# A change to a kernel

A Trainium2 kernel in raw Bass. Each change is traced through the code before it is run; then its result is given, and at the end why.

## The inputs

From the reference program:

~~~python
kernel_name = 'mk_audio_tower_d2_tok_audfeat768_r4_2b9d48'
~~~

The reference program's inputs, by name, type and shape:

~~~text
x: float32 [64, 256, 192]
L0_tok_w: float32 [192, 192]
L0_attn_time_decay: float32 [192]
L0_attn_time_first: float32 [192]
L0_attn_time_mix_k: float32 [1, 1, 192]
L0_attn_time_mix_v: float32 [1, 1, 192]
L0_attn_time_mix_r: float32 [1, 1, 192]
L0_attn_Wk: float32 [192, 192]
L0_attn_Wv: float32 [192, 192]
L0_attn_Wr: float32 [192, 192]
L0_attn_Wo: float32 [192, 192]
L0_ffn_in_weight: float32 [768, 192]
L0_ffn_in_bias: float32 [768]
L0_ffn_out_weight: float32 [768, 192]
L1_attn_Wq: float32 [192, 192]
L1_attn_Wk: float32 [192, 192]
L1_attn_bk: float32 [192]
L1_attn_Wv: float32 [192, 192]
L1_attn_bv: float32 [192]
L1_attn_gq: float32 [192]
L1_attn_gk: float32 [192]
L1_attn_Wo: float32 [192, 192]
L1_attn_bo: float32 [192]
L1_ffn_router_w: float32 [8, 192]
L1_ffn_w1: float32 [8, 192, 768]
L1_ffn_b1: float32 [8, 768]
L1_ffn_w2: float32 [8, 768, 192]
L1_ffn_b2: float32 [8, 192]
~~~

## The kernel

This version passes the check below. Parts that the changes do not touch are left out, as marked.

~~~python
from contextlib import ExitStack
import concourse.bass as bass
from concourse import mybir
ALU = mybir.AluOpType
ACT = mybir.ActivationFunctionType
AX = mybir.AxisListType
F32 = mybir.dt.float32
F32R = mybir.dt.float32r
BF16 = mybir.dt.bfloat16
U32 = mybir.dt.uint32
I32 = mybir.dt.int32
P = 128
EPS = 1e-5
STATE_FLOOR = -1e38
Z_CAP = 60.0
class Chain:
    def __init__(self, engine, sem, per_round):
        self.engine, self.sem, self.per_round = engine, sem, per_round
    def begin(self, r, n=0):
        self.base, self.n = r * self.per_round, n
    def link(self, ins, alone=None):
        self.n += 1
        ins.then_inc(self.sem, 1)
        self.engine.wait_ge(self.sem, self.base + self.n)
        if alone:
            alone(self.engine)
    def end(self):
        assert self.n == self.per_round, (self.n, self.per_round)
def build_tower(nc, a, out):
    NB, T2, C = a["x"].shape
    T = T2 // 2
    F = a["L0_ffn_upT"].shape[1]
    E = a["L1_ffn_routerT"].shape[1]
    HEADS, HD = 12, C // 12
    KC, CL = 2, C - P
    G = 4
    NG = NB // G
    N = G * T
    FM = F // P
    HJ, HC = 4, HEADS // 4
    ET = 512
    ES = ET // P
    REGION = NB * T + ET
    NF, EH = NB * T * 2 // ET, ET // 2
    NT = NF + E - 1
    MAXT = NB * T // ET
    HB, LB = 2, 4
    CH = 128
    INFO = 8
    ROW = INFO + C + CL
    assert T == P and N == 512 and 2 * CL == P and NT > 2 * LB
    rows_in = nc.dram_tensor("expert_rows_in", (E * REGION + ET, ROW), F32).ap()
    total = out.rearrange("b p c -> (b p) c")
    b1_columns = nc.dram_tensor("b1_columns", (E * P, FM), F32).ap()
    with ExitStack() as ctx:
        def sb(name, shape, dt=F32):
            return ctx.enter_context(nc.sbuf_tensor(name, shape, dt))
        ps = ctx.enter_context(nc.psum_tensor("ps", [P, 8, 512], F32))
# ... lines 59 to 65 left out
        def sg(name, shape, dt=F32):
            return towers.enter_context(nc.sbuf_tensor(name, shape, dt))
        before = sg("before", [P, P], BF16)
# ... lines 69 to 109 left out
        def flat(n):
            return buf[n][:, :]
        def steps(n):
            return buf[n][:, :].rearrange("p (s t) -> p s t", t=T)
# ... lines 114 to 121 left out
        hB = sg("hB", [P, G, C])
# ... lines 123 to 140 left out
        shiftR = sg("shiftR", [P, G])
        qk = sg("qk", [P, G, 2, C])
        v_s = sg("v_s", [P, G, C])
        stats_qk = sg("stats_qk", [P, 2 * G, 6])
        mv_qk = sg("mv_qk", [P, 2 * G, 2])
        rstd_qk = sg("rstd_qk", [P, 2 * G])
        shift_qk = sg("shift_qk", [P, 2 * G])
        qpad = sg("qpad", [P, G, HEADS, 32])
        kpad = sg("kpad", [P, G, HEADS, 32])
        qT = sg("qT", [P, 2, HC * P])
        kT = sg("kT", [P, G, HC * P])
        probs = sg("probs", [P, 2, HEADS, P])
        hid = sg("hid", [P, FM, N])
        nmax = sg("nmax", [P, G, HJ, HC])
        psums = sg("psums", [P, G, HEADS])
        rsums = sg("rsums", [P, G, HEADS])
        vpad = sg("vpad", [P, 2, HEADS // 2, 96])
        oT = sg("oT", [P, 2, 2, P])
        top8 = sg("top8", [P, G, 8])
# ... lines 160 to 207 left out
        def ring(depth, name, shape, dt=F32):
            return [sb(f"{name}{b}", shape, dt) for b in range(depth)]
# ... lines 210 to 226 left out
        names = """tok_in weights_in passed gaps_zeroed ident_ready pool_consts dve_consts
# ... lines 228 to 231 left out
            oproj_psum h_kept hB_ready
            b_stats b_rstd b_hn b_hT_psum b_hT up_psum hid_ready down_psum hC_ready
            c_stats c_rstd c_hn c_hT_psum c_hT
            res_ready qkv_psum qkv_out qk_stats qk_rstd q_norm k_norm kT_psum kT_ready qT_psum qT_ready
            scores_psum max_ready exp_ready vpad_ready oT_psum oT_ready aproj_psum hF_ready h_stored
            r_stats r_rstd r_hn r_hT_psum r_hT r_twice
# ... lines 238 to 244 left out
        S = {n: ctx.enter_context(nc.semaphore(n)) for n in names}
        e_w1 = [ctx.enter_context(nc.semaphore(f"e_w1_{b}")) for b in range(HB)]
        e_w2 = [ctx.enter_context(nc.semaphore(f"e_w2_{b}")) for b in range(HB)]
        e_bias = [ctx.enter_context(nc.semaphore(f"e_bias{b}")) for b in range(LB)]
        N_LOADS, SP_LOADS = 38, 29
        W1_LOADS, BIAS_LOADS = 3, 2
        e_rows_in = [ctx.enter_context(nc.semaphore(f"e_rows_in{b}")) for b in range(LB)]
        block = ctx.enter_context(nc.Block())
        def stand_alone(engine):
            engine.sem_inc(S["passed"], 1)
        def queries_bank(t):
            return ps[:, 7 if t == 0 else 3, 0:HC * P]
        def stages(i):
            if isinstance(i, int):
                return [i - n if 0 <= i - n < NG else None for n in range(-1, 5)]
            return [i - n for n in range(-1, 5)]
        def rounds(engine, round_):
            for i in range(-1, 5):
                round_(i)
            with engine.Fori(5, NG - 1) as i:
                round_(i)
            for i in range(NG - 1, NG + 4):
                round_(i)
        def expert_steps(engine, step, first):
            for j in range(first, LB):
                step((j // LB, j % LB))
            whole = (NF - 2) // LB
            with engine.Fori(1, whole) as i:
                for u in range(LB):
                    step((i, u))
            for j in range(whole * LB, NT + 1):
                step((j // LB, j % LB))
        def shift(t, d):
            i, u = t
            i, u = i + (u + d) // LB, (u + d) % LB
            if isinstance(i, int) and not 0 <= LB * i + u < NT:
                return None
            return (i, u)
        def number(t):
            return LB * t[0] + t[1]
        def uses(t):
            return (LB // HB) * t[0] + t[1] // HB + 1
        def at_least(t, n):
            return not isinstance(t[0], int) or number(t) >= n
        def subtiles(t):
            return ES if not isinstance(t[0], int) or number(t) < NF else ES // 2
        def rows_of(t):
            return subtiles(t) * P
        def added(t, d):
            j = number(t) + d + 1
            if not isinstance(t[0], int):
                return 16 * ES * j
            return 16 * (ES * min(j, NF) + ES // 2 * max(j - NF, 0))
        def chunked(w, ap):
            return [(w[:, 0], ap[0:P]), (w[:, 1], ap[CL:C])]
        def row(ap):
            return ap.rearrange("(o n) -> o n", o=1)
# ... lines 302 to 345 left out
            def load_x(g):
                sp.wait_ge(S["a_stats"], g)
                sp.dma_start(xt[:, :, :], x_view[:, bass.ds(g * G, G), :]).then_inc(S["x_loaded"], 16)
            total_view = total.rearrange("(b p) c -> p b c", p=T)
            def store_h(g):
                sp.wait_ge(S["hF_ready"], G * (g + 1))
                sp.dma_start(total_view[:, bass.ds(g * G, G), :], resC[:, :, :]).then_inc(S["h_stored"], 16)
            def keep_h(g):
                sp.wait_ge(S["a_stats"], g + 1)
                if not isinstance(g, int) or g > 0:
                    sp.wait_ge(S["hB_ready"], g)
                sp.dma_start(hA_kept[:, :, :], hA[:, :, :]).then_inc(S["h_kept"], 16)
# ... lines 358 to 426 left out
        def _(pe):
            def transposes(src, bank):
                for t in range(G):
                    for k in range(KC):
                        last = nc.tensor.transpose(ps[:, bank + k, t * T:(t + 1) * T],
                                                   src[:, t, k * CL:k * CL + P], ident[:, :])
                return last
            def rest(n):
                return slice(CL * (1 - n), CL * (1 - n) + CL)
# ... lines 436 to 446 left out
                def o(n, t):
                    return ps[:, bank + n, t * C:(t + 1) * C]
                def x(n, t, k):
                    at = k * N + (2 * n + t) * T
                    return xT[:, at:at + T]
# ... lines 452 to 457 left out
            def a_delta(g):
                pe.wait_ge(S["x_diffed"], g + 1)
                if isinstance(g, int) and g == 0:
                    pe.wait_ge(S["ident_ready"], 1)
                if not isinstance(g, int) or g > 0:
                    pe.wait_ge(S["v_ready"], g)
                transposes(xt, 0).then_inc(S["dT_psum"], 1)
            def a_scores(g):
                pe.wait_ge(S["dT_ready"], g + 1)
                if isinstance(g, int) and g == 0:
                    pe.wait_ge(S["tok_in"], 16 * KC)
                tokens_out(0, dT, w_tok).then_inc(S["tok_psum"], 1)
            def expert_biases():
                pe.wait_ge(S["b1_in"], 16)
                nc.tensor.transpose(ps[0:P, 7, 0:E * FM], b1_rows,
                                    ident[0:E * FM, 0:E * FM]).then_inc(S["b1_psum"], 1)
            def a_hidden(g):
                if isinstance(g, int) and g == 0:
                    expert_biases()
                pe.wait_ge(S["a_hn"], g + 1)
                if not isinstance(g, int) or g > 0:
                    pe.wait_ge(S["hB_ready"], g)
                transposes(hnA, 0).then_inc(S["a_hT_psum"], 1)
            def a_r(g):
                if isinstance(g, int) and g == 0:
                    pe.wait_ge(S["weights_in"], 16 * N_LOADS)
                    pe.wait_ge(S["pool_consts"], 1)
                    pe.wait_ge(S["dve_consts"], 1)
                    pe.wait_ge(S["b1_ready"], 1)
                pe.wait_ge(S["xr_ready"], g + 1)
                channels_out(0, w_r, xr).then_inc(S["r_psum"], 1)
            def a_k(g):
                pe.wait_ge(S["xk_ready"], g + 1)
                pe.wait_ge(S["tanh_r_ready"], g + 1)
                channels_out(0, w_k, xk).then_inc(S["k_psum"], 1)
            def a_v(g):
                pe.wait_ge(S["xv_ready"], g + 1)
                pe.wait_ge(S["k_ready"], g + 1)
                channels_out(0, w_v, xv).then_inc(S["v_psum"], 1)
            def a_project(g, ga):
                pe.wait_ge(S["sy_ready"], g + 1)
                if ga is not None:
                    pe.wait_ge(S["tanh_ready"], ga + 1)
                tokens_out(0, sy, w_o).then_inc(S["oproj_psum"], 1)
            def b_transposes(g):
                pe.wait_ge(S["b_hn"], g + 1)
                if not isinstance(g, int) or g > 1:
                    pe.wait_ge(S["hF_ready"], G * (g - 1))
                transposes(hnB, 2).then_inc(S["b_hT_psum"], 1)
            def c_transposes(g):
                pe.wait_ge(S["c_hn"], g + 1)
                if not isinstance(g, int) or g > 0:
                    pe.wait_ge(S["exp_ready"], 2 * G * g - 1)
                transposes(hnC, 4).then_inc(S["c_hT_psum"], 1)
            def r_transposes(g, gc):
                pe.wait_ge(S["r_hn"], g + 1)
                if gc is not None:
                    pe.wait_ge(S["qkv_out"], G * gc + G)
                transposes(hnR, 4).then_inc(S["r_hT_psum"], 1)
# ... lines 517 to 528 left out
            def b_mlp_down(g, ts):
                pe.wait_ge(S["hid_ready"], FM * g + FM)
                for t in ts:
                    for m in range(FM):
                        last = nc.tensor.matmul(ps[:, 2 + t // 2, (t % 2) * C:(t % 2 + 1) * C],
                                                hid[:, m, t * T:(t + 1) * T], w_down[:, m, :],
                                                start=(m == 0), stop=(m == FM - 1))
                if t == G - 1:
                    last.then_inc(S["down_psum"], 1)
            def c_qkv(g, ts):
                pe.wait_ge(S["c_hT"], g + 1)
                half = C + C // 2
                def o(t, n):
                    return ps[:, 4 + 2 * (t % 2) + n, 0:half]
                for t in ts:
                    if t == 1 and (not isinstance(g, int) or g > 0):
# ... lines 545 to 547 left out
                    for n in range(2):
                        nc.tensor.matmul(o(t, n), hTC[:, n, t * T:(t + 1) * T], w_qkv[:, n, n, :],
                                         start=True, stop=False)
                    nc.tensor.matmul(o(t, 0)[:, C:half], ones_bf[:, :], b_qkv[:, 0:C // 2], start=False, stop=False)
                    nc.tensor.matmul(o(t, 1), ones_bf[:, :], b_qkv[:, C // 2:2 * C], start=False, stop=False)
                for t in ts:
                    for n in range(2):
                        last = nc.tensor.matmul(o(t, n), hTC[rest(n), 1 - n, t * T:(t + 1) * T],
                                                w_qkv[rest(n), 1 - n, n, :], start=False, stop=True)
                    last.then_inc(S["qkv_psum"], 1)
            def heads_transposed(bank, src, t):
                for c in range(HC):
                    last = nc.tensor.transpose(ps[:, bank, c * P:(c + 1) * P],
                                               src[:, t, HJ * c:HJ * c + HJ, :].rearrange("p h d -> p (h d)"),
                                               ident[:, :])
                return last
            def counts(groups):
                pe.wait_ge(S["base_ready"], groups)
                nc.tensor.matmul(ps[:, 7, 0:E], ones_bf[:, :], run_bf[:, :],
                                 start=True, stop=True).then_inc(S["counts_psum"], 1)
            def c_keys(g, gr):
                if gr is not None:
                    pe.wait_ge(S["slots_ready"], gr + 1)
                pe.wait_ge(S["k_norm"], g + 1)
                if isinstance(gr, int) and gr == NG - 2:
                    counts(gr + 1)
                    pe.wait_ge(S["pads_ready"], 1)
                for t in range(G):
                    heads_transposed(4 + t, kpad, t).then_inc(S["kT_psum"], 1)
            def c_queries(g, t, gb=None):
                if t == 0:
                    pe.wait_ge(S["q_norm"], g + 1)
                    pe.wait_ge(S["kT_ready"], G * g + G)
                else:
                    pe.wait_ge(S["qT_ready"], G * g + t)
                    if gb is not None:
                        pe.wait_ge(S["hC_ready"], gb + 1)
                heads_transposed(7 if t == 0 else 3, qpad, t).then_inc(S["qT_psum"], 1)
            def c_scores(g, t, half):
                if half == 0:
                    pe.wait_ge(S["qT_ready"], G * g + t + 1)
                if t == 0:
                    pe.wait_ge(S["kT_ready"], G * g + G)
                else:
                    pe.wait_ge(S["exp_ready"], 2 * (G * g + t - 1) + half + 1)
                for c in range(HC):
                    for j in (2 * half, 2 * half + 1):
                        rows, heads = slice(32 * j, 32 * j + 32), slice(c * P, (c + 1) * P)
                        last = nc.tensor.matmul(ps[:, 4 + j, heads], kT[rows, t, heads], qT[rows, t % 2, heads],
                                                start=True, stop=True)
                last.then_inc(S["scores_psum"], 1)
            def c_values(g, t, gb):
                pe.wait_ge(S["vpad_ready"], G * g + t + 1)
                if t == 0 and gb is not None:
                    pe.wait_ge(S["hC_ready"], gb + 1)
                if t > 0:
                    pe.wait_ge(S["oT_ready"], G * g + t)
                for pairs in (range(0, 4), range(4, HEADS // 2)):
                    for odd in range(2):
                        for n in pairs:
                            rows = 32 * (n % 4)
                            last = nc.tensor.matmul(ps[rows:rows + 32, 2, n // 4 * P:(n // 4 + 1) * P],
                                                    vpad[:, t % 2, n, 32 * odd:32 * odd + 32],
                                                    probs[:, t % 2, 2 * n + odd, :],
                                                    start=(odd == 0), stop=(odd == 1))
                last.then_inc(S["oT_psum"], 1)
            def c_project(g, t):
                pe.wait_ge(S["oT_ready"], G * g + t + 1)
                if t == 0:
                    pe.wait_ge(S["qT_ready"], G * g + G)
                else:
                    pe.wait_ge(S["hF_ready"], G * g + t)
                for c, rows in enumerate((P, C - P + 1)):
                    last = nc.tensor.matmul(ps[:, 3, 0:C], oT[0:rows, t % 2, c, :], w_ao[0:rows, c, :],
                                            start=(c == 0), stop=(c == 1))
                last.then_inc(S["aproj_psum"], 1)
            def r_logits(g):
                pe.wait_ge(S["r_hT"], g + 1)
                for k, rows in enumerate((slice(0, P), rest(0))):
                    for t in range(G):
                        last = nc.tensor.matmul(ps[:, 6, t * E:(t + 1) * E], hTC[rows, k, t * T:(t + 1) * T],
                                                w_router[rows, k, :], start=(k == 0 and t == 0),
                                                stop=(k == KC - 1 and t == G - 1))
                last.then_inc(S["logits_psum"], 1)
            def r_places(g):
# ... lines 633 to 635 left out
                def all_of(ap, n):
                    return ap.rearrange("p (o e) -> p o e", o=1).to_broadcast([P, n, E])
                place3 = ps[:, 7, 0:G * E].rearrange("p (t e) -> p t e", e=E)
                nc.tensor.matmul(place3, before[:, :], picked[:, :, :], start=True, stop=False)
                nc.tensor.matmul(place3, ones_bf[:, :], all_of(run_bf[:, :], G), start=False, stop=False)
                for t in range(G - 1):
                    last = nc.tensor.matmul(place3[:, t + 1:G, :], ones_bf[:, :], all_of(picked[:, t, :], G - 1 - t),
                                            start=False, stop=(t == G - 2))
                last.then_inc(S["place_psum"], 1)
            def round_(i):
                gn, ga, gb, gc, gr, _ = stages(i)
                if gr is not None: c_queries(gr, 3, gc)
                if ga is not None: a_k(ga)
                if gr is not None: c_values(gr, 1, gc)
                if gr is not None: c_scores(gr, 3, 0)
                if gr is not None: c_project(gr, 0)
                if gr is not None: c_scores(gr, 3, 1)
                if gr is not None: c_project(gr, 1)
                if gr is not None: c_values(gr, 2, gc)
                if ga is not None: a_v(ga)
                if gc is not None: c_transposes(gc)
                if gr is not None: c_project(gr, 2)
                if gc is not None: c_qkv(gc, (0, 1))
                if gr is not None: c_values(gr, 3, gc)
                if gn is not None: a_delta(gn)
                if gr is not None: c_project(gr, 3)
                if gc is not None: c_qkv(gc, (2, 3))
                if gb is not None: b_transposes(gb)
                if gn is not None: a_scores(gn)
                if gb is not None: b_mlp_up(gb, 0)
                if gr is not None: r_transposes(gr, gc)
                if gb is not None: b_mlp_up(gb, 1)
                if gr is not None: r_logits(gr)
                if gb is not None: b_mlp_up(gb, 2)
                if gb is not None: b_mlp_up(gb, 3)
                if gr is not None: r_places(gr)
                if gb is not None: b_mlp_up(gb, 4)
                if gb is not None: b_mlp_up(gb, 5)
                if gc is not None: c_keys(gc, gr)
                if gb is not None: b_mlp_down(gb, (0,))
                if gb is not None: b_mlp_down(gb, (1,))
                if gc is not None: c_queries(gc, 0)
                if gb is not None: b_mlp_down(gb, (2,))
                if gc is not None: c_scores(gc, 0, 0)
                if gc is not None: c_scores(gc, 0, 1)
                if gb is not None: b_mlp_down(gb, (3,))
                if ga is not None: a_project(ga, gn)
                if gc is not None: c_queries(gc, 1, gb)
                if gc is not None: c_scores(gc, 1, 0)
                if gn is not None: a_hidden(gn)
                if gc is not None: c_scores(gc, 1, 1)
                if gc is not None: c_queries(gc, 2, gb)
                if gc is not None: c_values(gc, 0, gb)
                if gc is not None: c_scores(gc, 2, 0)
                if gn is not None: a_r(gn)
                if gc is not None: c_scores(gc, 2, 1)
            rounds(pe, round_)
            pe.wait_ge(S["slots_ready"], NG)
            counts(NG)
            def e_transposes(t):
                j, u = number(t), t[1]
                pe.wait_ge(e_rows_in[u], (t[0] + 1) * 16)
                if at_least(t, 1):
                    pe.wait_ge(S["x_low"], j)
                    pe.wait_ge(S["e_hid"], FM * (j - 1) + 4)
                for s in range(subtiles(t)):
                    for k in range(2):
                        last = nc.tensor.transpose(ps[:, 2 + k, s * P:(s + 1) * P],
                                                   ex[u][:, s, INFO + k * CH:INFO + (k + 1) * CH], ident[:, :])
                last.then_inc(S["e_xT_psum"], 1)
            def e_up(t):
# ... lines 707 to 712 left out
                for m in range(FM):
# ... lines 714 to 719 left out
                    for n, (w, x) in enumerate(terms):
                        last = nc.tensor.matmul(ps[:, m % 4, 0:n_rows], w, x, start=(n == 0), stop=(n == len(terms) - 1))
                    last.then_inc(S["e_up_psum"], 1)
            def e_down(t):
# ... lines 724 to 737 left out
            def e_step(t):
                if shift(t, 1):
                    e_up(shift(t, 1))
                if shift(t, 2):
                    e_transposes(shift(t, 2))
                if shift(t, 0):
                    e_down(t)
            expert_steps(pe, e_step, -2)
        @block.scalar
        def _(act):
            def two(bank, rows, cols):
                return ps[0:rows, bank:bank + 2, 0:cols]
            def normalise(dst, src, scale, bias, ts):
                for n, t in enumerate(ts):
                    last = nc.scalar.activation(dst(n), src(n), ACT.Identity, bias=bias[:, t:t + 1],
                                                scale=scale[:, t:t + 1])
                return last
            def ln_out(g, name, dst, src, scale, bias):
                act.wait_ge(S[f"{name}_rstd"], g + 1)
                normalise(lambda t: dst[:, t, :], lambda t: src[:, t, :], scale, bias,
                          range(G)).then_inc(S[f"{name}_hn"], 1)
            def r_out(g):
                if not isinstance(g, int) or g > 0:
                    act.wait_ge(S["scattered"], 16 * 2 * G * g)
                ln_out(g, "r", hnR, resC, rstdR, shiftR)
            def c_residual(g):
                act.wait_ge(S["c_rstd"], g + 1)
                if not isinstance(g, int) or g > 0:
                    act.wait_ge(S["r_hn"], g)
                    act.wait_ge(S["h_stored"], 16 * g)
                normalise(lambda t: resC[:, t, :], lambda t: hC[:, t, :], twiceC, shiftC,
                          range(G)).then_inc(S["res_ready"], 1)
            def heads(ap):
                return ap.rearrange("p (h d) -> p h d", d=HD)
            def c_k_norm(g):
                act.wait_ge(S["qk_rstd"], g + 1)
                normalise(lambda t: kpad[:, t, :, 0:HD], lambda t: heads(qk[:, t, 1, :]), rstd_qk, shift_qk,
                          range(1, 2 * G, 2)).then_inc(S["k_norm"], 1)
            def c_q_norm(g):
                act.wait_ge(S["qk_rstd"], g + 1)
                normalise(lambda t: qpad[:, t, :, 0:HD], lambda t: heads(qk[:, t, 0, :]), rstd_qk, shift_qk,
                          range(0, 2 * G, 2)).then_inc(S["q_norm"], 1)
            def a_delta(g):
                act.wait_ge(S["dT_psum"], g + 1)
                nc.scalar.activation(dT.rearrange("p (k n) -> p k n", k=KC), two(0, P, N),
                                     ACT.Copy).then_inc(S["dT_ready"], 1)
            def a_scores(g):
                act.wait_ge(S["tok_psum"], g + 1)
                nc.scalar.activation(tanh_d.rearrange("p (h t) c -> p h (t c)", h=2), two(0, P, 2 * C),
                                     ACT.Tanh, scale=0.5).then_inc(S["tanh_ready"], 1)
            def expert_biases():
                act.wait_ge(S["b1_psum"], 1)
                nc.scalar.activation(b1_cols, ps[0:P, 7, 0:E * FM], ACT.Copy).then_inc(S["b1_ready"], 1)
                act.wait_ge(S["b1_ready"], 1)
                act.dma_start(b1_columns.rearrange("(e p) m -> p e m", p=P),
                              b1_cols.rearrange("p (e m) -> p e m", m=FM)).then_inc(S["b1_stored"], 16)
            def a_hidden(g):
                act.wait_ge(S["a_hT_psum"], g + 1)
                nc.scalar.activation(hTA[:, :, 1:T + 1],
                                     two(0, P, N).rearrange("p k (g t) -> p (k g) t", t=T),
                                     ACT.Copy).then_inc(S["a_hT"], 1)
            def a_gate(g):
                if isinstance(g, int) and g == 0:
                    expert_biases()
                    act.wait_ge(S["weights_in"], 16 * N_LOADS)
                    act.wait_ge(S["dve_consts"], 1)
                act.wait_ge(S["r_psum"], g + 1)
                nc.scalar.activation(tanh_r[:, :].rearrange("p (k n) -> p k n", k=KC), two(0, P, N),
                                     ACT.Tanh, scale=0.5).then_inc(S["tanh_r_ready"], 1)
            def a_kv(g, name, dst):
                act.wait_ge(S[f"{name}_psum"], g + 1)
                nc.scalar.activation(dst[:, :].rearrange("p (k n) -> p k n", k=KC), two(0, P, N),
                                     ACT.Copy).then_inc(S[f"{name}_ready"], 1)
            def a_keep_exp(g):
                act.wait_ge(S["keep_arg"], g + 1)
                nc.scalar.activation(keep[:, :, 1:T], keep[:, :, 1:T], ACT.Exp).then_inc(S["keep_ready"], 1)
            def a_take_exp(g):
                act.wait_ge(S["take_arg"], g + 1)
                nc.scalar.activation(take, take, ACT.Exp).then_inc(S["take_ready"], 1)
            def a_z_exp(g):
                act.wait_ge(S["z_ready"], g + 1)
                nc.scalar.activation(z_s, z_s, ACT.Exp).then_inc(S["zexp_ready"], 1)
            def transposed(g, name, dst, bank):
                act.wait_ge(S[f"{name}_hT_psum"], g + 1)
                nc.scalar.activation(dst[:, :, :], two(bank, P, N), ACT.Copy).then_inc(S[f"{name}_hT"], 1)
            def b_gelu(g, m):
                if isinstance(g, int) and g == 0 and m == 0:
                    act.wait_ge(S["b1_stored"], 16)
                act.wait_ge(S["up_psum"], FM * g + m + 1)
                nc.scalar.activation(hid[:, m, :], ps[:, 2 + m % 2, :], ACT.Gelu,
                                     bias=b_up[:, m:m + 1]).then_inc(S["hid_ready"], 1)
            def c_qkv(g, t):
                act.wait_ge(S["qkv_psum"], G * g + t + 1)
                if not isinstance(g, int) or g > 0:
                    act.wait_ge(S["vpad_ready"], G * (g - 1) + t + 1)
                bank = 4 + 2 * (t % 2)
                nc.scalar.activation(qk[:, t, :, :], two(bank, P, C), ACT.Copy)
                nc.scalar.activation(v_s[:, t, :].rearrange("p (two c) -> p two c", two=2),
                                     ps[:, bank:bank + 2, C:C + C // 2], ACT.Copy).then_inc(S["qkv_out"], 1)
            def c_queries(g, t):
                act.wait_ge(S["qT_psum"], G * g + t + 1)
                nc.scalar.activation(qT[:, t % 2, :], queries_bank(t), ACT.Copy).then_inc(S["qT_ready"], 1)
            def c_exps(g, t, half):
                act.wait_ge(S["max_ready"], 2 * (G * g + t) + half + 1)
                for j in (2 * half, 2 * half + 1):
                    for c in range(HC):
                        last = nc.scalar.activation(probs[:, t % 2, HJ * c + j, :], ps[:, 4 + j, c * P:(c + 1) * P],
                                                    ACT.Exp, bias=nmax[:, t, j, c:c + 1],
                                                    accum_out=psums[:, t, HJ * c + j:HJ * c + j + 1])
                last.then_inc(S["exp_ready"], 1)
            def c_values(g, t):
                act.wait_ge(S["oT_psum"], G * g + t + 1)
                nc.scalar.activation(oT[:, t % 2, 0, :], ps[:, 2, 0:P], ACT.Copy)
                nc.scalar.activation(oT[0:C - P, t % 2, 1, :], ps[0:C - P, 2, P:2 * P],
                                     ACT.Copy).then_inc(S["oT_ready"], 1)
            def r_twice(g):
                act.wait_ge(S["r_hn"], g + 1)
                nc.scalar.activation(hnR_twice, hnR[:, :, CH:C], ACT.Copy).then_inc(S["r_twice"], 1)
            def r_gap(g):
                act.wait_ge(S["gap_ready"], g + 1)
                if not isinstance(g, int) or g > 0:
                    act.wait_ge(S["scattered"], 16 * 2 * G * g)
                nc.scalar.activation(rowR[:, :, 0], gap[:, :], ACT.Tanh, scale=-0.5).then_inc(S["egap_ready"], 1)
            def round_(i):
                gn, ga, gb, gc, gr, gs = stages(i)
                if gs is not None: r_gap(gs)
                if ga is not None: a_scores(ga)
                if gc is not None: b_gelu(gc, 4)
                if gc is not None: b_gelu(gc, 5)
                if gr is not None: c_q_norm(gr)
                if gr is not None: c_residual(gr)
                if gr is not None: c_queries(gr, 0)
                if ga is not None: ln_out(ga, "a", hnA, hA, rstdA, shiftA)
                if gr is not None: c_exps(gr, 0, 0)
                if gr is not None: c_queries(gr, 1)
                if gr is not None: c_exps(gr, 0, 1)
                if ga is not None: a_hidden(ga)
                if gr is not None: c_exps(gr, 1, 0)
                if gr is not None: c_queries(gr, 2)
                if gr is not None: c_exps(gr, 1, 1)
                if gc is not None: ln_out(gc, "c", hnC, hC, rstdC, shiftC)
                if ga is not None: a_gate(ga)
                if gr is not None: c_exps(gr, 2, 0)
                if gr is not None: c_queries(gr, 3)
                if gr is not None: c_values(gr, 0)
                if gr is not None: c_exps(gr, 2, 1)
                if gr is not None: c_values(gr, 1)
                if ga is not None: a_kv(ga, "k", k_s)
                if gr is not None: c_exps(gr, 3, 0)
                if gr is not None: c_exps(gr, 3, 1)
                if gr is not None: c_values(gr, 2)
                if gc is not None: transposed(gc, "c", hTC, 4)
                if ga is not None: a_kv(ga, "v", v_c)
                if ga is not None: a_take_exp(ga)
                if ga is not None: a_keep_exp(ga)
                if gc is not None: c_qkv(gc, 0)
                if gc is not None: c_qkv(gc, 1)
                if gr is not None: c_values(gr, 3)
                if gb is not None: ln_out(gb, "b", hnB, hB, rstdB, shiftB)
                if gn is not None: a_delta(gn)
                if gc is not None: c_qkv(gc, 2)
                if gc is not None: c_qkv(gc, 3)
                if ga is not None: a_z_exp(ga)
                if gb is not None: transposed(gb, "b", hTB, 2)
                if gr is not None: r_out(gr)
                if gr is not None: transposed(gr, "r", hTC, 4)
                if gb is not None: b_gelu(gb, 0)
                if gb is not None: b_gelu(gb, 1)
                if gr is not None: r_twice(gr)
                if gc is not None: c_k_norm(gc)
                if gb is not None: b_gelu(gb, 2)
                if gb is not None: b_gelu(gb, 3)
# ... lines 910 to 922 left out
            def e_weights(t):
                b = t[1] % HB
                act.wait_ge(e_w1[b], uses(t) * 16 * W1_LOADS)
                if at_least(t, HB):
                    act.wait_ge(S["e_up_psum"], FM * (number(t) - HB + 1))
                nc.scalar.activation(w1_hi[b][:, :, :], w1_raw[b][:, :, :], ACT.Copy).then_inc(S["w_high"], 1)
            def e_rows(t):
                b = t[1] % HB
                act.wait_ge(S["e_xT_psum"], number(t) + 1)
                if at_least(t, HB):
                    act.wait_ge(S["e_up_psum"], FM * (number(t) - HB + 1))
                nc.scalar.activation(x_hl[b][:, :, 0:rows_of(t)], ps[:, 2:4, 0:rows_of(t)],
                                     ACT.Copy).then_inc(S["x_high"], 1)
            def e_gelu(t):
                j, u, b, n = number(t), t[1], t[1] % HB, rows_of(t)
# ... lines 938 to 948 left out
            def e_step(t):
                if shift(t, 2):
                    e_weights(shift(t, 2))
                if shift(t, 1):
                    e_gelu(shift(t, 1))
                if shift(t, 2):
                    e_rows(shift(t, 2))
# ... lines 956 to 1029 left out
            def round_(i):
                _, ga, _, gc, gr, gs = stages(i)
                if gc is not None: rstd(gc, "b", rstdB[:, :], shiftB[:, :], mvB, G)
                if gs is not None: rstd(gs, "r", rstdR[:, :], shiftR[:, :], mvR, G)
                if gs is not None: r_tokens(gs)
                if gr is not None: rstd(gr, "qk", rstd_qk[:, :], shift_qk[:, :], mv_qk, 2 * G)
                if ga is not None: rstd(ga, "a", rstdA[:, :], shiftA[:, :], mvA, G)
                if gs is not None: r_count(gs)
                if gc is not None: rstd(gc, "c", rstdC[:, :], shiftC[:, :], mvC, G)
                if gs is not None: r_scatter(gs)
            rounds(pool, round_)
            def e_weights(t):
                b = t[1] % HB
                pool.wait_ge(S["w_high"], number(t) + 1)
                if at_least(t, HB):
                    pool.wait_ge(S["e_up_psum"], FM * (number(t) - HB + 1))
                nc.gpsimd.tensor_tensor(w1_lo[b][:, :, :], w1_raw[b][:, :, :], w1_hi[b][:, :, :].bitcast(F32),
                                        ALU.subtract).then_inc(S["w_low"], 1)
# ... lines 1048 to 1058 left out
            def e_step(t):
                if shift(t, 2):
                    e_weights(shift(t, 2))
                if shift(t, -1):
                    e_add(shift(t, -1))
# ... lines 1064 to 1066 left out
        def _(dve):
# ... lines 1068 to 1113 left out
            def statistics(chain, src, st, mv, n):
                for t in range(n):
                    last = nc.vector.bn_stats(st[:, t, :], src(t))
                chain.link(last, stand_alone)
                for t in range(n):
                    last = nc.vector.bn_aggr(mv[:, t, :], st[:, t, :])
                return last
            def a_delta(g):
                dve.wait_ge(S["x_loaded"], 16 * (g + 1))
                nc.vector.tensor_tensor(delta, xt[:, :, 0:C], xt[:, :, C:2 * C],
                                        ALU.subtract).then_inc(S["x_diffed"], 1)
                if isinstance(g, int) and g == 0:
                    zeros()
# ... lines 1127 to 1135 left out
            def a_mix(g):
                if isinstance(g, int) and g == 0:
                    constants()
                dve.wait_ge(S["a_hT"], g + 1)
                tok.begin(g, 3)
                tok.link(nc.vector.tensor_tensor(diff, hTA[:, :, 1:T + 1], hTA[:, :, 0:T], ALU.subtract))
                tok.end()
                for mix, dst, name in ((4, xr, "xr_ready"), (2, xk, "xk_ready"), (3, xv, "xv_ready")):
                    for k in range(KC):
                        last = nc.vector.scalar_tensor_tensor(
                            dst[:, k * N:(k + 1) * N].rearrange("p (g t) -> p g t", t=T),
                            diff[:, k * G:(k + 1) * G, :], chan[:, mix, k:k + 1],
                            hTA[:, k * G:(k + 1) * G, 0:T], ALU.mult, ALU.add)
                    last.then_inc(S[name], 1)
            M = KC * N
# ... lines 1151 to 1175 left out
            def a_scan_p(g):
                wkv.begin(g, 2)
                dve.wait_ge(S["take_ready"], g + 1)
                dve.wait_ge(S["v_ready"], g + 1)
                wkv.link(nc.vector.tensor_tensor(take_v, take, v_c[:, :], ALU.mult))
                dve.wait_ge(S["keep_ready"], g + 1)
                nc.vector.tensor_tensor_scan(p_s[:, 1:M + 1], keep_flat, take_v, 0.0, ALU.mult, ALU.add)
            def a_scan_q(g):
                wkv.begin(g, 3)
                wkv.link(nc.vector.tensor_tensor_scan(q_s[:, 1:M + 1], keep_flat, take, 0.0, ALU.mult, ALU.add))
            def a_denominator(g):
                wkv.begin(g, 4)
                dve.wait_ge(S["zexp_ready"], g + 1)
                wkv.link(nc.vector.tensor_tensor(keep_flat, z_s, q_s[:, 0:M], ALU.add))
            def a_numerator(g):
                wkv.begin(g, 6)
                wkv.link(nc.vector.tensor_tensor(take_v, z_s, v_c[:, :], ALU.mult))
                wkv.link(nc.vector.tensor_tensor(take_v, take_v, p_s[:, 0:M], ALU.add))
            def a_reciprocal(g, n):
                q = M // 4
                last = nc.vector.reciprocal(keep_flat[:, n * q:(n + 1) * q], keep_flat[:, n * q:(n + 1) * q])
                if n == 3:
                    wkv.begin(g, 5)
                    wkv.link(last)
            def a_gate(g):
                dve.wait_ge(S["tanh_r_ready"], g + 1)
                wkv.begin(g, 8)
                wkv.link(nc.vector.scalar_tensor_tensor(take, tanh_r[:, :], 1.0, take_v, ALU.add, ALU.mult))
                wkv.end()
                nc.vector.tensor_tensor(sy[:, :], take, keep_flat, ALU.mult).then_inc(S["sy_ready"], 1)
            def a_residual(g):
                dve.wait_ge(S["oproj_psum"], g + 1)
                dve.wait_ge(S["h_kept"], 16 * (g + 1))
                nc.vector.scalar_tensor_tensor(
                    hB[:, :, :].rearrange("p (h t) c -> p h (t c)", h=2), ps[:, 0:2, 0:2 * C], 0.5,
                    hA_kept[:, :, :].rearrange("p (h t) c -> p h (t c)", h=2), ALU.mult,
                    ALU.add).then_inc(S["hB_ready"], 1)
            def ln_stats(g, name, src, st, mv):
                chain = lns[name]
                chain.begin(g)
                statistics(chain, lambda t: src[:, t, :], st, mv, G).then_inc(S[f"{name}_stats"], 1)
                chain.end()
            def b_mlp_add(g, gc):
                dve.wait_ge(S["down_psum"], g + 1)
                if gc is not None:
                    dve.wait_ge(S["res_ready"], gc + 1)
                nc.vector.tensor_tensor(hC[:, :, :].rearrange("p (h t) c -> p h (t c)", h=2), ps[:, 2:4, 0:2 * C],
                                        hB[:, :, :].rearrange("p (h t) c -> p h (t c)", h=2),
                                        ALU.add).then_inc(S["hC_ready"], 1)
                dve.wait_ge(S["hC_ready"], g + 1)
                ln_stats(g, "c", hC, statsC, mvC)
            def b_stats(g):
                dve.wait_ge(S["hB_ready"], g + 1)
                ln_stats(g, "b", hB, statsB, mvB)
            def c_qk_stats(g):
                dve.wait_ge(S["qkv_out"], G * g + G)
                qkc.begin(g)
                statistics(qkc, lambda n: qk[:, n // 2, n % 2, :], stats_qk, mv_qk, 2 * G).then_inc(S["qk_stats"], 1)
                qkc.end()
            def c_keys(g, t):
                dve.wait_ge(S["kT_psum"], G * g + t + 1)
                nc.vector.tensor_tensor(kT[:, t, :].rearrange("p (c k) -> p c k", k=P),
                                        ps[:, 4 + t, 0:HC * P].rearrange("p (c k) -> p c k", k=P),
                                        gamma[:, :].rearrange("p (c o) -> p c o", o=1).to_broadcast([P, HC, P]),
                                        ALU.mult).then_inc(S["kT_ready"], 1)
            def c_max(g, t, half):
                dve.wait_ge(S["scores_psum"], 2 * (G * g + t) + half + 1)
                nc.vector.tensor_reduce(nmax[:, t, 2 * half:2 * half + 2, :],
                                        ps[:, 4 + 2 * half:6 + 2 * half, 0:HC * P]
                                        .rearrange("p j (c q) -> p j c q", q=P),
                                        AX.X, ALU.max, negate=True).then_inc(S["max_ready"], 1)
            def c_values(g, t):
                vch.begin(g, t)
                dve.wait_ge(S["exp_ready"], 2 * (G * g + t + 1))
                vch.link(nc.vector.reciprocal(rsums[:, t, :], psums[:, t, :]))
                nc.vector.tensor_tensor(
                    vpad[:, t % 2, :, :].rearrange("p n (two w) -> p n two w", two=2)[:, :, :, 0:HD],
                    v_s[:, t, :].rearrange("p (n two d) -> p n two d", two=2, d=HD),
                    rsums[:, t, :].rearrange("p (n two o) -> p n two o", two=2, o=1)
                    .to_broadcast([P, HEADS // 2, 2, HD]),
                    ALU.mult).then_inc(S["vpad_ready"], 1)
                if t == G - 1:
                    vch.end()
# ... lines 1259 to 1276 left out
            def pad_fill():
                table.begin(0)
                link = table.link
                dve.wait_ge(S["a_stats"], NG)
                link(nc.vector.memset(pad_tile, 0.0))
                nc.vector.tensor_copy(pad_tile[:, :, 4], pad_token[:, :]).then_inc(S["pad_tile_ready"], 1)
            def pad_rows():
                dve.wait_ge(S["counts_psum"], 1)
                table.link(nc.vector.tensor_copy(n_tok[:, :], ps[:, 7, 0:E]))
                nc.vector.tensor_tensor(pad_row[:, :], n_tok[0:1, :], region_off[0:1, 0, :],
                                        ALU.add).then_inc(S["pads_ready"], 1)
# ... lines 1288 to 1332 left out
            def round_(i):
                gn, ga, gb, gc, gr, gs = stages(i)
                if gb is not None: a_reciprocal(gb, 0)
                if gb is not None: a_reciprocal(gb, 1)
                if gb is not None: a_reciprocal(gb, 2)
                if gs is not None: r_pick(gs)
                if gb is not None: a_reciprocal(gb, 3)
                if gs is not None: r_place(gs)
                if ga is not None: a_tokens(ga)
                if gr is not None: c_keys(gr, 0)
                if gr is not None: c_keys(gr, 1)
                if gr is not None: c_keys(gr, 2)
                if gr is not None: c_keys(gr, 3)
                if gb is not None: a_numerator(gb)
                if gb is not None: a_gate(gb)
                if gr is not None: c_max(gr, 0, 0)
                if gn is not None: a_delta(gn)
                if gr is not None: c_max(gr, 0, 1)
                if gc is not None: b_mlp_add(gc, gr)
                if gb is not None: a_residual(gb)
                if gr is not None: c_max(gr, 1, 0)
                if gr is not None: c_max(gr, 1, 1)
                if gr is not None: c_values(gr, 0)
                if ga is not None: a_mix(ga)
                if gr is not None: c_max(gr, 2, 0)
                if gb is not None: b_stats(gb)
                if gr is not None: c_max(gr, 2, 1)
                if gr is not None: c_values(gr, 1)
                if gr is not None: c_max(gr, 3, 0)
                if gr is not None: c_attn_add(gr, 0)
                if gr is not None: c_values(gr, 2)
                if gr is not None: c_max(gr, 3, 1)
                if gr is not None: c_attn_add(gr, 1)
                if ga is not None: a_exponents(ga)
                if gr is not None: c_attn_add(gr, 2)
                if ga is not None: a_fraction_args(ga)
                if gr is not None: c_values(gr, 3)
                if ga is not None: a_scan_p(ga)
                if gr is not None: c_attn_add(gr, 3)
                if ga is not None: a_scan_q(ga)
                if gc is not None: c_qk_stats(gc)
                if ga is not None: a_denominator(ga)
            rounds(dve, round_)
            link = table.link
# ... lines 1377 to 1383 left out
            def per(ap, n, shape):
                return ap.rearrange("p (o e) -> p o e" if n else "p (e o) -> p e o", o=1).to_broadcast(shape)
            nc.vector.tensor_scalar(nth_half[:, :], unit[:, NF:NT], float(-NF), None, ALU.add)
            link(nc.vector.tensor_scalar(n_less[:, :], n_tok[:, :], float(-EH), None, ALU.add))
# ... lines 1388 to 1446 left out
            def e_low(t):
                j, b, n = number(t), t[1] % HB, rows_of(t)
                for m in range(FM):
                    dve.wait_ge(S["e_hid"], FM * j + m + 1)
                    nc.vector.tensor_tensor(h_lo[b][:, m, 0:n], h_full[:, m, 0:n], h_hi[b][:, m, 0:n].bitcast(F32),
                                            ALU.subtract).then_inc(S["e_hid_low"], 1)
            def e_rows(t):
                b, n = t[1] % HB, rows_of(t)
                dve.wait_ge(S["x_high"], number(t) + 1)
                nc.vector.tensor_tensor(x_lo[b][:, 0:n], ps[:, 2, 0:n], x_hl[b][:, 0, 0:n].bitcast(F32), ALU.subtract)
                nc.vector.tensor_tensor(x_hl[b][CL:P, 1, 0:n], ps[CL:P, 3, 0:n], x_hl[b][CL:P, 1, 0:n].bitcast(F32),
                                        ALU.subtract).then_inc(S["x_low"], 1)
# ... lines 1459 to 1499 left out
def kernel(**inputs):
# ... lines 1501 to 1506 left out
    def chunks(v):
        return v.reshape(2, -1).T
# ... lines 1509 to 1530 left out
    for name, v in laid.items():
        v = _np.ascontiguousarray(v)
        arrays[f"in_{name}"] = v
        args[name] = nc.dram_tensor(f"in_{name}", v.shape, _mybir.dt.from_np(v.dtype), kind="ExternalInput").ap()
    B, T2, C = w["x"].shape
    out = nc.dram_tensor("out_0", (B, T2 // 2, C), _mybir.dt.float32, kind="ExternalOutput").ap()
# ... lines 1537 to 1539 left out
~~~

## The check

Each version is built for the chip and then run in the instruction-level simulator with its race detector on. The run must end, and the outputs must be finite and agree with the reference within bounds. A version can fail by a data race, a semaphore race, a deadlock, NaN or inf, wrong values, a read of memory that it has not written, or a refusal by the build. The simulator fills memory that was never written with NaN and refuses most reads of bytes that still belong to an earlier tile.

## Change 1, to the kernel above

~~~diff
--- before.py
+++ after.py
@@ -147,7 +147,7 @@
         shift_qk = sg("shift_qk", [P, 2 * G])
         qpad = sg("qpad", [P, G, HEADS, 32])
         kpad = sg("kpad", [P, G, HEADS, 32])
-        qT = sg("qT", [P, 2, HC * P])
+        qT = sg("qT", [P, G, HC * P])
         kT = sg("kT", [P, G, HC * P])
         probs = sg("probs", [P, 2, HEADS, P])
         hid = sg("hid", [P, FM, N])
@@ -252,8 +252,6 @@
         block = ctx.enter_context(nc.Block())
         def stand_alone(engine):
             engine.sem_inc(S["passed"], 1)
-        def queries_bank(t):
-            return ps[:, 7 if t == 0 else 3, 0:HC * P]
         def stages(i):
             if isinstance(i, int):
                 return [i - n if 0 <= i - n < NG else None for n in range(-1, 5)]
@@ -574,26 +572,20 @@
                     pe.wait_ge(S["pads_ready"], 1)
                 for t in range(G):
                     heads_transposed(4 + t, kpad, t).then_inc(S["kT_psum"], 1)
-            def c_queries(g, t, gb=None):
+            def c_queries(g):
+                pe.wait_ge(S["q_norm"], g + 1)
+                for t in range(G):
+                    pe.wait_ge(S["kT_ready"], G * g + t + 1)
+                    heads_transposed(4 + t, qpad, t).then_inc(S["qT_psum"], 1)
+            def c_scores(g, t, half):
                 if t == 0:
-                    pe.wait_ge(S["q_norm"], g + 1)
-                    pe.wait_ge(S["kT_ready"], G * g + G)
-                else:
-                    pe.wait_ge(S["qT_ready"], G * g + t)
-                    if gb is not None:
-                        pe.wait_ge(S["hC_ready"], gb + 1)
-                heads_transposed(7 if t == 0 else 3, qpad, t).then_inc(S["qT_psum"], 1)
-            def c_scores(g, t, half):
-                if half == 0:
-                    pe.wait_ge(S["qT_ready"], G * g + t + 1)
-                if t == 0:
-                    pe.wait_ge(S["kT_ready"], G * g + G)
+                    pe.wait_ge(S["qT_ready"], G * g + 2 * half + 2)
                 else:
                     pe.wait_ge(S["exp_ready"], 2 * (G * g + t - 1) + half + 1)
                 for c in range(HC):
                     for j in (2 * half, 2 * half + 1):
                         rows, heads = slice(32 * j, 32 * j + 32), slice(c * P, (c + 1) * P)
-                        last = nc.tensor.matmul(ps[:, 4 + j, heads], kT[rows, t, heads], qT[rows, t % 2, heads],
+                        last = nc.tensor.matmul(ps[:, 4 + j, heads], kT[rows, t, heads], qT[rows, t, heads],
                                                 start=True, stop=True)
                 last.then_inc(S["scores_psum"], 1)
             def c_values(g, t, gb):
@@ -613,9 +605,7 @@
                 last.then_inc(S["oT_psum"], 1)
             def c_project(g, t):
                 pe.wait_ge(S["oT_ready"], G * g + t + 1)
-                if t == 0:
-                    pe.wait_ge(S["qT_ready"], G * g + G)
-                else:
+                if t > 0:
                     pe.wait_ge(S["hF_ready"], G * g + t)
                 for c, rows in enumerate((P, C - P + 1)):
                     last = nc.tensor.matmul(ps[:, 3, 0:C], oT[0:rows, t % 2, c, :], w_ao[0:rows, c, :],
@@ -644,7 +634,6 @@
                 last.then_inc(S["place_psum"], 1)
             def round_(i):
                 gn, ga, gb, gc, gr, _ = stages(i)
-                if gr is not None: c_queries(gr, 3, gc)
                 if ga is not None: a_k(ga)
                 if gr is not None: c_values(gr, 1, gc)
                 if gr is not None: c_scores(gr, 3, 0)
@@ -674,17 +663,15 @@
                 if gc is not None: c_keys(gc, gr)
                 if gb is not None: b_mlp_down(gb, (0,))
                 if gb is not None: b_mlp_down(gb, (1,))
-                if gc is not None: c_queries(gc, 0)
+                if gc is not None: c_queries(gc)
+                if gc is not None: c_scores(gc, 0, 0)
                 if gb is not None: b_mlp_down(gb, (2,))
-                if gc is not None: c_scores(gc, 0, 0)
                 if gc is not None: c_scores(gc, 0, 1)
+                if ga is not None: a_project(ga, gn)
+                if gc is not None: c_scores(gc, 1, 0)
                 if gb is not None: b_mlp_down(gb, (3,))
-                if ga is not None: a_project(ga, gn)
-                if gc is not None: c_queries(gc, 1, gb)
-                if gc is not None: c_scores(gc, 1, 0)
                 if gn is not None: a_hidden(gn)
                 if gc is not None: c_scores(gc, 1, 1)
-                if gc is not None: c_queries(gc, 2, gb)
                 if gc is not None: c_values(gc, 0, gb)
                 if gc is not None: c_scores(gc, 2, 0)
                 if gn is not None: a_r(gn)
@@ -836,7 +823,7 @@
                                      ps[:, bank:bank + 2, C:C + C // 2], ACT.Copy).then_inc(S["qkv_out"], 1)
             def c_queries(g, t):
                 act.wait_ge(S["qT_psum"], G * g + t + 1)
-                nc.scalar.activation(qT[:, t % 2, :], queries_bank(t), ACT.Copy).then_inc(S["qT_ready"], 1)
+                nc.scalar.activation(qT[:, t, :], ps[:, 4 + t, 0:HC * P], ACT.Copy).then_inc(S["qT_ready"], 1)
             def c_exps(g, t, half):
                 act.wait_ge(S["max_ready"], 2 * (G * g + t) + half + 1)
                 for j in (2 * half, 2 * half + 1):
@@ -865,20 +852,20 @@
                 if gc is not None: b_gelu(gc, 4)
                 if gc is not None: b_gelu(gc, 5)
                 if gr is not None: c_q_norm(gr)
+                if gr is not None: c_queries(gr, 0)
+                if gr is not None: c_queries(gr, 1)
+                if gr is not None: c_queries(gr, 2)
+                if gr is not None: c_queries(gr, 3)
                 if gr is not None: c_residual(gr)
-                if gr is not None: c_queries(gr, 0)
                 if ga is not None: ln_out(ga, "a", hnA, hA, rstdA, shiftA)
                 if gr is not None: c_exps(gr, 0, 0)
-                if gr is not None: c_queries(gr, 1)
                 if gr is not None: c_exps(gr, 0, 1)
                 if ga is not None: a_hidden(ga)
                 if gr is not None: c_exps(gr, 1, 0)
-                if gr is not None: c_queries(gr, 2)
                 if gr is not None: c_exps(gr, 1, 1)
                 if gc is not None: ln_out(gc, "c", hnC, hC, rstdC, shiftC)
                 if ga is not None: a_gate(ga)
                 if gr is not None: c_exps(gr, 2, 0)
-                if gr is not None: c_queries(gr, 3)
                 if gr is not None: c_values(gr, 0)
                 if gr is not None: c_exps(gr, 2, 1)
                 if gr is not None: c_values(gr, 1)
@@ -1348,9 +1335,9 @@
                 if gr is not None: c_max(gr, 0, 0)
                 if gn is not None: a_delta(gn)
                 if gr is not None: c_max(gr, 0, 1)
-                if gc is not None: b_mlp_add(gc, gr)
                 if gb is not None: a_residual(gb)
                 if gr is not None: c_max(gr, 1, 0)
+                if gc is not None: b_mlp_add(gc, gr)
                 if gr is not None: c_max(gr, 1, 1)
                 if gr is not None: c_values(gr, 0)
                 if ga is not None: a_mix(ga)
~~~

### Trace

1. The diff, hunk by hunk.
 - `qT` grows from `[P, 2, HC * P]` to `[P, G, HC * P]`.
 - `queries_bank` (bank 7 for t=0, bank 3 otherwise) is deleted.
 - PE `c_queries` now does four transposes into banks 4+t, waiting `q_norm` once and `kT_ready` per t; the `hC_ready` and `qT_ready` waits go. `c_scores` t=0 waits `qT_ready >= G*g + 2*half + 2`, and reads `qT[rows, t, heads]`.
 - `c_project` loses the t=0 wait on `qT_ready`.
 - PE round: `c_queries(gr, 3, gc)`, `(gc, 1, gb)` and `(gc, 2, gb)` go; scores, `b_mlp_down` and `a_project` are reordered.
 - ACT `c_queries` reads bank 4+t and writes `qT[:, t, :]`; all four calls come after `c_q_norm`, before `c_residual`.
 - DVE round: `b_mlp_add(gc, gr)` moves from before `a_residual(gb)` to after `c_max(gr, 1, 0)`. Buffers: `hB`, `hC`, banks 0 to 3.

2. Size of `qT`. HC = 3, so a slot is 384 fp32 = 1536 bytes, and growth is 3072 bytes per partition. The full total cannot be formed, since many allocations are left out. The transpose operands keep shape and dtype, and 384 fp32 fits a 2 KiB bank.

3. Banks 4 to 7, keys then queries. Could a query transpose hit a bank DVE still reads? DVE `c_keys(g, t)` reads `ps[:, 4 + t, ...]` and increments `kT_ready`; PE waits `G * g + t + 1` before writing bank 4+t. For g=0, t=2 that is value 3, given after the third read. Closed by `pe.wait_ge(S["kT_ready"], G * g + t + 1)`.

4. Queries then scores. Half 0 writes banks 4 and 5, half 1 banks 6 and 7. For g=0 the waits are `qT_ready` 2 and 4: ACT has finished banks 4, 5 and then 6, 7. `kT_ready` reached G*g+4 inside `c_queries`. For t=1, half 0, `qT[:, 1]` was the second copy, already covered by the wait for 2. For t=2 and 3 the PE has passed the wait for 4. All reads of `qT` are of written slots.

5. Overwriting `qT` and `qpad` in the next group. ACT waits `qT_psum` for g+1, signalled by PE after `c_scores(g, 3, 1)` in PE order, and matmuls complete in order. `qpad` is rewritten after ACT has waited on all four `qT_psum` of the previous group. Both close.

6. Bank 3 without the old waits. `c_project(g, 0)` writes bank 3. Is `b_mlp_add`'s read of banks 2:4 over? `c_values(gc, 0, gb)` in the previous PE round waits `hC_ready` gb+1 and precedes it. In the tail, where gb is None, the last reader is `c_attn_add(g-1, 3)`; DVE runs `c_keys(g, ...)` after it, in a strict FIFO queue, and PE waited `kT_ready` for g. Ordinary rounds also have `b_transposes` waiting `hF_ready` G*(g-1). Closed.

7. Circular waits. PE: down(0), down(1), queries, scores(0,0), down(2), scores(0,1), `a_project`, scores(1,0), down(3). ACT: gelu 4 and 5, `c_q_norm`, four queries, `c_residual`, `ln_out` a, exps(0,0). DVE: `c_keys`, numerator, gate, max(0,0), `a_delta`, max(0,1), `a_residual`, max(1,0), `b_mlp_add`. PE down(0) needs gelus 4, 5, which come before ACT's query copies. `a_residual` needs `oproj_psum`, and PE's `a_project` needs `sy_ready`, given before max(0,0). PE scores(1,0) needs exps(0,0), whose max is earlier on DVE. `b_mlp_add` needs `down_psum`, after scores(1,0), and `res_ready`, before the exps. PE `c_values(gc, 0, gb)` needs `hC_ready`, and its only predecessors on DVE are served. No cycle in the printed lines.

8. The DVE swap. `hB = sg("hB", [P, G, C])` has one slot. `a_residual(g)` writes all of it: `hB[:, :, :]...then_inc(S["hB_ready"], 1)`. `b_mlp_add(g, gc)` reads all of it as the second input of the add into `hC`. Do the two calls touch the same group? `stages(i)` gives gb = i-1, gc = i-2.
 - i = 1: gb = 0, gc None. Only `a_residual(0)` runs; `hB` is group 0.
 - i = 2: gb = 1, gc = 0. Formerly `b_mlp_add(0)` read group 0, then group 1 was written. Now `a_residual(1)` overwrites `hB` and `b_mlp_add(0)` follows.
 - Middle i = 5: `a_residual(4)` precedes `b_mlp_add(3)`.
 - i = NG+1: gb None, gc = NG-1, so the last group is read intact.
 So every group but the last gets the next group's residual added.

9. Is the new write-then-read of `hB` ordered on DVE? The Trainium skill's page on VectorE perf modes says the DRAIN does not make a same-engine read-after-write safe and that a semaphore is one of the things that remove the stale read. The kernel follows this elsewhere: `b_stats` opens with `dve.wait_ge(S["hB_ready"], g + 1)`, and `b_mlp_add` waits `hC_ready` before its statistics. Between `a_residual(1)` and `b_mlp_add(0)` DVE waits `scores_psum`, `down_psum` and `res_ready` only.

10. Could those waits carry `hB_ready` 2 indirectly? `scores_psum` and `down_psum` come from PE. Its printed wait on `hB_ready` is in `a_hidden(gn)`, placed after `b_mlp_down(gb, (3,))`, so it comes after the increment. PE's latest exp wait before them is exps(0,0), resting on max(0,0), which precedes `a_residual` on DVE. `res_ready` comes from ACT's `c_residual`, before the exps. `c_max(gr, 1, 0)` stands between, but DVE waits on no completion of it; in round 2 gr is None, so not even that op is there. At i = 2 the write and the read are adjacent DVE instructions apart from waits that do not cover the write. The read-after-write is unordered.

11. ACT's earlier read of `hB` in `ln_out` b against the early `a_residual`: PE `a_project` stands after `b_mlp_down`, which waits `hid_ready` FM*g+FM, downstream of `b_hn`. Ordered. The left-out parts of `a_exponents`, `c_attn_add` and others do not bear on `hB` as far as the printed lines show.

12. Weighing. The query rework on PE and ACT holds. The DVE move breaks `hB` in two ways, both certain from round 2: the residual belongs to the wrong group, and the read follows its writer on the same engine with no completion wait. The numbers are compared only once the run ends, while the race detector meets the unordered pair at the first occurrence. The forecast is a data race on `hB`, with wrong values as the alternative if the detector takes DVE program order as enough.

Verdict before the run: it fails with a data race (chance of passing: 2 in 100).

### Result

The version failed with a data race.

~~~text
RaceCondition: Single-core race (core 0)
READ(hB) without proper synchronization with prior op WRITE(hB) which is DVE instruction #127, but this READ is only synchronized with DVE instructions through #125.
Prior Instruction I-8924 : DVE TensorScalarPtr wait:S[h_kept]>=32 out=[dt.float32@hB_set:[[768, 128], [1, 768]]] in=[dt.float32@ps_set:[[4096, 128], [512, 2], [1, 384]], 0.5, dt.float32@hA_kept_set:[[768, 128], [1, 768]]] op0=AluOpType.mult reverse0=False op1=AluOpType.add reverse1=False apply_transpose=False is_tensor_scalar_addr=False is_scalar_tensor_tensor=True is_tensor_tensor_scan=False negate_second_output=False  update:S[hB_ready]++1
Current Instruction I-8926 : DVE TensorTensor wait:S[down_psum]>=1 out=[dt.float32@hC_set:[[768, 128], [1, 768]]] in=[dt.float32@ps_set+1024:[[4096, 128], [512, 2], [1, 384]], dt.float32@hB_set:[[768, 128], [1, 768]]] op=AluOpType.add  update:S[hC_ready]++1
~~~

## Trying a fix

Steps 8 to 10 found this. Instruction I-8924, `h_kept` 32, is `a_residual(1)` writing `hB` as DVE #127; I-8926, `down_psum` 1, is `b_mlp_add(0)` reading it, synchronized only through #125. The repair must restore read-before-overwrite; an `hB_ready` wait alone would leave the wrong group.

~~~diff
--- before.py
+++ after.py
@@ -1336,7 +1336,7 @@
                 if gn is not None: a_delta(gn)
                 if gr is not None: c_max(gr, 0, 1)
-                if gb is not None: a_residual(gb)
                 if gr is not None: c_max(gr, 1, 0)
                 if gc is not None: b_mlp_add(gc, gr)
+                if gb is not None: a_residual(gb)
                 if gr is not None: c_max(gr, 1, 1)
                 if gr is not None: c_values(gr, 0)
~~~

`b_mlp_add(0)` now reads group 0 before `a_residual(1)` replaces it, and `b_mlp_add` stays after `c_max(gr, 1, 0)`. PE reaches `down_psum` through `a_project` and `c_scores(gc, 1, 0)`, neither needing the delayed residual; `a_hidden`, which needs `hB_ready`, follows. No wait count or space changes. The remaining risk is a hidden second fault in left-out waits on banks 4 to 7, judged small. Chance of passing: 88 in 100.

The patched version passed the check.

The run confirms that `b_mlp_add` before `a_residual` clears the race and gives values within bounds; the patched version was not run on a chip. The patch cures the fault and keeps the query rework and the later `b_mlp_add`. It gives up the early `a_residual`, which now stands after both `c_max(gr, 1, 0)` and `b_mlp_add`. By the printed waits, the pair in that order before `c_max(gr, 1, 0)` would likely serve too.

## Why change 1 failed

The deciding rule is on the Trainium skill's VectorE page: queue order does not make a same-engine read-after-write safe. Before the change, `b_mlp_add` read the group whose write `b_stats` had already waited for, and its own `hC_ready` wait completed before the overwrite.

A chip would be harmed: even with perfect ordering, every group but the last would get its successor's residual. Those values were not compared, because the race stopped the version first.

The trace in hindsight. The forecast was right; steps 8 to 10 decided it.

Step 9 is false in "Between `a_residual(1)` and `b_mlp_add(0)` DVE waits `scores_psum`, `down_psum` and `res_ready` only". In that round gr = 2 - 3, so None: only `down_psum` is waited for, as step 10's own remark on gr implies.

Step 6's tail argument named the left-out `c_attn_add`, and step 7's cycle check also had left-out parts. The patched version keeps the query rework and PE's new order, so its passing run bears out step 6's bank 3 argument and shows no deadlock in that order. DVE's order in step 7 was not run to its end: the race stopped the failing version, and the patch moves `a_residual`. The wrong-group fault of step 8 is absent from the patched version.

To carry over. When two calls on one engine that share a single-slot buffer are swapped across pipeline stages, compute each call's group in the first round where both run. Then check that the reader still precedes the overwrite and has completed before it, as `b_mlp_add`'s own `hC_ready` wait ensures here, and that a read after a write stands behind a wait or an explicit drain that covers the writer's completion, directly or through another engine.
